# A change to a kernel

A Trainium2 kernel in raw Bass. Each change is traced through the code before it is run; then its result is given, and at the end why.

## The inputs

From the reference program:

~~~python
kernel_name = 'mk_seq_preln_d1_jaxref_r4_edf942'
_drawn_inputs = setup_inputs
def setup_inputs(seed: int=0):
    np.random.seed(seed)
    _w = jnp.asarray
    def _L0_attn_setup():
        import jax, jax.numpy as jnp
        import numpy as np
        import math
        B, S, D = (8, 512, 256)
        def _trunc_normal(key, shape, fan_in, fan_out):
            std = math.sqrt(2.0 / (fan_in + fan_out))
            return jax.random.truncated_normal(key, -3.0, 3.0, shape, jnp.float32) * std
        key = jax.random.key(seed)
        kx, kq, kk, kv, ko = jax.random.split(key, 5)
        return {'in_features': jax.random.normal(kx, (B, S, D), jnp.float32), 'Wq': _trunc_normal(kq, (D, D), D, D), 'Wk': _trunc_normal(kk, (D, D), D, D), 'Wv': _trunc_normal(kv, (D, D), D, D), 'Wo': _trunc_normal(ko, (D, D), D, D)}
    _L0_attn_in = _L0_attn_setup()
    def _L0_ffn_setup():
        import jax, jax.numpy as jnp
        import numpy as np
        E = 8
        D = 256
        H = 512
        TOP_K = 2
        key = jax.random.key(seed)
        k_x, k_g, k_w1, k_w2 = jax.random.split(key, 4)
        B, S = (4, 512)
        inp = {'input': jax.random.normal(k_x, (B, S, D), dtype=jnp.float32), 'Wg': jax.random.normal(k_g, (D, E), dtype=jnp.float32) * 0.02, 'W1': jax.random.normal(k_w1, (E, D, H), dtype=jnp.float32) * 0.02, 'b1': jnp.zeros((E, H), dtype=jnp.float32), 'W2': jax.random.normal(k_w2, (E, H, D), dtype=jnp.float32) * 0.02, 'b2': jnp.zeros((E, D), dtype=jnp.float32)}
        return inp
    _L0_ffn_in = _L0_ffn_setup()
    _d = {'L0_attn_in_features': _L0_attn_in['in_features'], 'L0_attn_Wq': _L0_attn_in['Wq'], 'L0_attn_Wk': _L0_attn_in['Wk'], 'L0_attn_Wv': _L0_attn_in['Wv'], 'L0_attn_Wo': _L0_attn_in['Wo'], 'L0_ffn_Wg': _L0_ffn_in['Wg'], 'L0_ffn_W1': _L0_ffn_in['W1'], 'L0_ffn_b1': _L0_ffn_in['b1'], 'L0_ffn_W2': _L0_ffn_in['W2'], 'L0_ffn_b2': _L0_ffn_in['b2']}
    _x0 = _d['L0_attn_in_features']
    _d['L0_attn_in_features'] = jax.random.normal(jax.random.fold_in(jax.random.key(seed), 1), (1, 4096, 256), dtype=_x0.dtype)
    del _x0
    return _d
def setup_inputs(seed=0):
    import zlib
    import numpy as np
    out = dict(_drawn_inputs(seed))
    spreads = {'L0_ffn_b1': (0.0, 0.365), 'L0_ffn_b2': (0.0, 0.1)}
    factors = {}
    for name, (base, spread) in spreads.items():
        noise = np.random.default_rng([zlib.crc32(name.encode()), seed]).standard_normal(out[name].shape)
        drawn = base * np.exp(spread * noise) if base else spread * noise
        out[name] = jnp.asarray(drawn.astype(out[name].dtype))
    for name, factor in factors.items():
        out[name] = (out[name] * factor).astype(out[name].dtype)
    return out
~~~

## The kernel

This version passes the check below. Parts that the changes do not touch are left out, as marked.

~~~python
from contextlib import ExitStack
import numpy as np
import concourse.bass as bass
from concourse import mybir
F32, F32R, I32, U32 = (mybir.dt.float32, mybir.dt.float32r, mybir.dt.int32, mybir.dt.uint32)
ALU, ACT, AX = mybir.AluOpType, mybir.ActivationFunctionType, mybir.AxisListType
BF16 = mybir.dt.bfloat16
P = 128
S, D, E, H = 4096, 256, 8, 512
DC, HC = D // P, H // P
NT = S // P
NP2 = NT // 2
SCALE = 1.0 / float(np.sqrt(D))
EPS = 1e-5
LOW = -3.0e38
REGION = S + P
ZERO_TILE = E * REGION
ROW = D + 4
C_TOK, C_E1, C_GD, C_G2 = D, D + 1, D + 2, D + 3
E_BITS = E.bit_length() - 1
FU = 8
FT = 2 * S // P + E - 1
TAB = 11
NA = 40
RA = NA // FU
assert NA <= 4 * (TAB + 1) - (E - 1) and NA % FU == 0
FR = FT // FU
REST = FT - FR * FU
FTP = (FR + 1) * FU
# ... lines 30 to 38 stand in the diff
RING = SLOTS * 4 * P
UNITS = [(b, i) for b in ORDER for i in range(b + 1)]
PLACE = [k for k, b in enumerate(ORDER) for _ in range(b + 1)]
NU = len(UNITS)
def first(k):
    return PLACE.index(k)
def last(k):
    return first(k) + ORDER[k]
def pair_of(u):
# ... lines 48 to 54 stand in the diff
        if k <= BIG:
            products.append(max(scores[last(k)] + LEAD, products[-1] + 1 if products else 0))
        else:
            products.append(products[-1] + 1)
    for u in reversed(range(last(BIG) + 1, NU)):
        k = PLACE[u]
        scores[u] = products[first(k)] - LEAD - 1 - (last(k) - u)
        if u + 1 < NU:
            scores[u] = min(scores[u], scores[u + 1] - 1)
    assert all(a < b for a, b in zip(scores, scores[1:]))
    return scores, products
SC_STEP, PV_STEP = steps_of_units()
STEPS = PV_STEP[-1] + 1
# ... lines 68 to 86 stand in the diff
    holder, slot, held = [None] * SLOTS, [], []
    for u in range(NU):
        ready = [k for k in range(SLOTS) if free[k] <= SC_STEP[u] and (holder[k] is None or free[k] < SC_STEP[u])]
        k = max(ready, key=lambda k: (NU - 17 <= u < NU - 5 and k in range(10, 14), k))
        slot.append(k)
        held.append(holder[k])
        holder[k], free[k] = u, PV_STEP[u]
    return slot, held, holder
SLOT, HELD, LAST_IN = ring_slots()
def products_until(byte0, byte1):
    size = 4 * 4 * P
    return max(LAST_IN[k] + 1 for k in range(byte0 // size, min((byte1 - 1) // size, SLOTS - 1) + 1))
W_LAST = [max(u for u in range(NU) if pair_of(u) // 2 == e) for e in range(E)]
W1_WAIT, W2_WAIT = 3, 4
def weight_jobs(steps, apart):
    jobs = [(e, E - 1, steps[E - 1] + n * apart) for n, e in enumerate((0, 1, E - 1))]
    return jobs + [(e, e, steps[e]) for e in reversed(range(PARKED, E - 1))]
PARKED = 2
W1_FREE = [max(SC_STEP[W_LAST[e]], V_STEP[-1]) + 1 for e in range(E)]
W2_FREE = [PV_STEP[W_LAST[e]] + 1 for e in range(E)]
W1_JOBS, W2_JOBS = weight_jobs(W1_FREE, 8), [(e, e, W2_FREE[e]) for e in reversed(range(E))]
W2_LATE = 2
W1_STEP, W2_STEP = ([step for _, _, step in jobs] for jobs in (W1_JOBS, W2_JOBS))
assert all(a < b for jobs in (W1_STEP, W2_STEP) for a, b in zip(jobs, jobs[1:]))
assert W1_STEP[-1] + W1_WAIT < END and W2_STEP[-1 - W2_LATE] + W2_WAIT + 1 < END and R_STEP[-1] + 1 < END
ROW_STEP = max(COPY_STEP, SC_STEP[-1]) + 1
ROWS_STEP = STEPS - 4
CHOOSE_TURN, MASK_TURN, STATS_TURN, SCALE_TURN = (3, 12), (2, 11), (4, 9), (4, 10)
RANK_TURN, NORM_TURN, SLOTS_TURN, SCATTER_TURN = (6, 16), (7, 16), (8, 17), (9, 18)
TAB_TURN, TAB_PS_TURN, TAB_COPY_TURN = 18, 22, 23
OPEN = 3
def moe_block(nc, x, wq, wk, wv, wo, wg, w1, b1, w2, b2, out):
    xg = nc.dram_tensor("xg_rows", (ZERO_TILE + SPARE * P, ROW), F32, kind="Internal").ap()
    w1_parts = [nc.dram_tensor(f"w1_{n}_parts", (PARKED, P, 4 * D), F32R, kind="Internal").ap() for n in ("hi", "lo")]
    x_tiles = x[0].rearrange("(n p) d -> p n d", p=P)
    out_tiles = out.rearrange("(n p) d -> p n d", p=P)
    es = ExitStack()
    with es:
        def sb(name, shape, dt=F32, stack=es):
            return stack.enter_context(nc.sbuf_tensor(name, shape, dt))
        def sem(name):
            return es.enter_context(nc.semaphore(name))
        ident = sb("ident", [P, P])
        ones_e = sb("ones_e", [P, E])
        upper = sb("upper", [P, P], BF16)
        ones_h = sb("ones_h", [P, P], BF16)
# ... lines 133 to 231 left out
        assert FX_AFTER <= NU - 4
# ... lines 233 to 235 left out
        ps_o = [ps[:, 6:8, 0:VW] if k > BIG and (k - BIG) % 2 else ps[:, 3:5, 0:VW] for k in range(NP2)]
        ps_x, ps_v, ps_r = ps[:, 5, :], ps[:, 6:8, 0:WW], ps[:, 7, :]
        ps_table = [ps[:, 5, :], ps_r]
        in_x = [BIG <= k < NP2 - 2 for k in range(NP2)]
# ... lines 240 to 265 left out
        x1_eps, x1_scaled, x2_ready, logit_ready = map(sem, ("x1_eps", "x1_scaled", "x2_ready", "logit_ready"))
        top_chain, top_ready, hot_chain, hot_ready = map(sem, ("top_chain", "top_ready", "hot_chain", "hot_ready"))
        gap_ready, ex_ready, rank_ps, slot_chain, slots_ready = map(
            sem, ("gap_ready", "ex_ready", "rank_ps", "slot_chain", "slots_ready"))
# ... lines 270 to 288 left out
        def at_step(steps, s):
            return [n for n, at_s in enumerate(steps) if at_s == s]
# ... lines 291 to 298 left out
        def toks(j):
            p = SEQ[j]
# ... lines 301 to 303 left out
        def word_registers(eng):
            return [eng.alloc_register(f"{w}_word_{eng.engine.name}") for w in ("last", "next")]
# ... lines 306 to 319 left out
        def _(sp):
            def load_x(j):
                p = SEQ[j]
                sp.dma_start(x_at(j), x_tiles[:, 2 * p:2 * p + 2, :]).then_inc(x_loaded[j], 16)
            def load_residual(k):
                b = ORDER[k]
# ... lines 326 to 329 left out
            def store_x1(k):
                b = ORDER[k]
# ... lines 332 to 358 left out
            for n, w in enumerate((wq, wk, wv, wo)):
# ... lines 360 to 365 left out
            for s in range(END):
                for k in at_step(OUT_STEP, s):
                    store_x1(k)
                for n in at_step(W1_STEP, s):
                    load_w1(n)
                for n in at_step(W2_STEP, s):
                    load_w2(n)
                for n in at_step(W1_STEP[:PARKED], s - W1_WAIT - 2):
                    park_w1(n)
                if s == PV_STEP[B1_AFTER]:
                    sp.wait_ge(pv_done, B1_AFTER)
                    sp.dma_start(b1_sb[:], b1[None, :, :].to_broadcast([P, E, H])).then_inc(fb_loaded, 16)
                if s == PV_STEP[B2_AFTER]:
                    sp.wait_ge(pv_done, B2_AFTER)
                    sp.dma_start(b2_sb[:], b2[None, :, :].to_broadcast([P, E, D])).then_inc(fb_loaded, 16)
                if s == ROW_STEP:
# ... lines 382 to 385 left out
                    sp.wait_ge(scores_ps, NU)
                    for u in range(FU):
                        load_rows(u, u)
                for k in at_step(R_STEP, s - 1):
# ... lines 390 to 426 left out
        def _(pe):
# ... lines 428 to 448 left out
            def values(j):
                p = SEQ[j]
# ... lines 451 to 460 left out
            def queries(k):
                j = AT[ORDER[k]]
                pe.wait_ge(xt_done, j + 1)
                take(x_bank, (q_done, k + 1))
                for m in range(DC):
                    col = slice(m * P, (m + 1) * P)
                    ins = three(ps_x[:, m * 2 * P:(m + 1) * 2 * P],
                                [((wa_hi[:, c, col], wa_lo[:, c, col]), (xt_hi[:, c, toks(j)], xt_lo[:, c, toks(j)]))
                                 for c in range(DC)])
                ins.then_inc(q_ps, 1)
            def scores(u):
                (b, i), k = UNITS[u], PLACE[u]
                if i == 0:
                    pe.wait_ge(q_done, k + 1)
                if k <= BIG:
                    pe.wait_ge(xt_done, AT[pair_of(u)] + 1)
                if u >= 2:
                    pe.wait_ge(scores_saved, u - 1)
                for a in range(2):
                    kt = 2 * pair_of(u) + a
                    keys = slice(kt * P, (kt + 1) * P)
                    q0 = P if i == 0 and a == 1 else 0
                    ins = three(ps_s[:, u % 2, a * 2 * P:(a + 1) * 2 * P - q0],
                                [((xt_hi[:, c, keys], xt_lo[:, c, keys]),
                                  (q_hi[:, k % 2, c, q0:2 * P], q_lo[:, k % 2, c, q0:2 * P])) for c in range(DC)])
                ins.then_inc(scores_ps, 1)
            def transpose_rows(t, u, early):
                pe.wait_ge(xf_loaded[u], 16 * (t // FU + 1) if isinstance(t, int) else 16 * early)
                if isinstance(t, int) and t == 0:
                    pe.wait_ge(max_all_done, NP2)
                else:
                    pe.wait_ge(fx_done, t)
                for c in range(DC):
                    ins = nc.tensor.transpose(f_x[:, c * P:(c + 1) * P], xf[:, u, c * P:(c + 1) * P], ident[:])
                ins.then_inc(fx_ps, 1)
            def transpose_max(k):
                pe.wait_ge(block_max_done, k + 1)
                if k > 0:
                    pe.wait_ge(max_all_done, k)
                for j in range(2):
                    ins = nc.tensor.transpose(ps_m[:, j * P:(j + 1) * P], block_max[:, j * P:(j + 1) * P], ident[:])
                ins.then_inc(max_t_ps, 1)
            def spread_max(k):
                pe.wait_ge(q_max_done, k + 1)
                for j in range(2):
                    ins = nc.tensor.transpose(ps_m[:, (2 + j) * P:(3 + j) * P],
                                              q_max[:, j:j + 1].to_broadcast([P, P]), ident[:])
                ins.then_inc(max_all_ps, 1)
            def weigh_values(u):
                (b, i), k = UNITS[u], PLACE[u]
# ... lines 511 to 520 stand in the diff
                        parts = [(2 * b, 0)] if j == 0 else [(2 * b, P), (2 * b + 1, 2 * P)]
                    else:
                        parts = [(2 * pair_of(u) + a, a * 2 * P + j * P) for a in range(2)]
                    for n, (kt, col) in enumerate(parts):
                        hi, lo = p_hi[:, u % 2, col:col + P], ring_lo[:, SLOT[u], col:col + P]
                        end = i == b and n == len(parts) - 1
                        nc.tensor.matmul(ps_o[k][:, j], hi, v_hi[:, kt], start=i == 0 and n == 0, stop=False,
                                         skip_group_check=True)
                        nc.tensor.matmul(ps_o[k][:, j, 0:VL], hi, v_lo[:, kt], start=False, stop=False,
                                         skip_group_check=True)
                        ins = nc.tensor.matmul(ps_o[k][:, j], lo, v_hi[:, kt], start=False, stop=end,
                                               skip_group_check=True)
                ins.then_inc(pv_done, 1)
            def rank(k):
                pe.wait_ge(hot_ready, k + 1)
                take(x_bank if in_x[k] else r_bank, (slots_ready, k + 1))
                flat = lambda m: m[:].rearrange("p k e -> p (k e)")
                nc.tensor.matmul(ps_rank[k], upper[:], flat(mask), start=True, stop=False)
                nc.tensor.matmul(ps_rank[k], ones_h[:], flat(base_row), start=False, stop=False)
                nc.tensor.matmul(ps_rank[k], ones_h[:], flat(cums), start=False, stop=True).then_inc(rank_ps, 1)
            def count_rows(n, k):
                pe.wait_ge(hot_ready, k + 1)
                take(x_bank if in_x[k] else r_bank, None)
                nc.tensor.matmul(ps_count[n], ones_h[:], base_row[:, 0], start=True, stop=False)
                nc.tensor.matmul(ps_count[n], ones_h[:], cums[:, 1], start=False, stop=False)
                nc.tensor.matmul(ps_count[n], ones_h[:], mask[:, 1], start=False, stop=True).then_inc(counts_ps, 1)
            def spread_tables(n):
                pe.wait_ge(tab_c_ready, n + 1)
                take(r_bank if n else x_bank, (tab_ready, n + 1))
                for k in range(3):
                    nc.tensor.transpose(ps_tab[n][:, k], tab_c[:, k:k + 1].to_broadcast([P, P]), ident[:])
                nc.tensor.matmul(ps_word[n], tab_cb[:].to_broadcast([P, P]), word_of[:], start=True, stop=True
                                 ).then_inc(tab_ps, 1)
            pe.wait_ge(consts_ready, 1)
            pe.wait_ge(wqk_loaded, 32)
            for ic in range(DC):
                for oc in range(DC):
                    ins = nc.tensor.matmul(ps_a[:, ic * D:(ic + 1) * D], raw[:, 0, oc, ic * P:(ic + 1) * P],
                                           raw[:, 1, oc, :], start=(oc == 0), stop=(oc == DC - 1))
            ins.then_inc(wstage_ps, 1)
            pe.wait_ge(wg_loaded, 16)
            for c in range(DC):
                ins = nc.tensor.matmul(ps_mean[:, 0:E], mean_of, wg_sb[:, c], start=c == 0, stop=c == DC - 1)
            ins.then_inc(wg_mean_ps, 1)
            pe.wait_ge(wvo_loaded, 32)
            for oc in range(DC):
                for cc in range(DC):
                    ins = nc.tensor.transpose(ps_wot[:, oc * D + cc * P:oc * D + (cc + 1) * P],
                                              raw[:, 3, cc, oc * P:(oc + 1) * P], ident[:])
            ins.then_inc(wstage_ps, 1)
            pe.wait_ge(wg_c_ready, 1)
            for oc in range(DC):
                for cc in range(DC):
                    ins = nc.tensor.matmul(ps_wog[:, oc * E:(oc + 1) * E], raw[:, 3, cc, oc * P:(oc + 1) * P],
                                           wg_c[:, cc], start=(cc == 0), stop=(cc == DC - 1))
            ins.then_inc(wog_ps, 1)
            transpose_x(0, ps_x)
            transpose_x(1, ps_r)
            pe.wait_ge(wstage_sb, 2)
            for dc in range(DC):
                for oc in range(DC):
                    ins = nc.tensor.matmul(ps_b[:, dc * D:(dc + 1) * D], raw[:, 2, oc, dc * P:(dc + 1) * P],
                                           wot[:, oc, :], start=(oc == 0), stop=(oc == DC - 1))
            pe.wait_ge(wog_ready, 1)
            for dc in range(DC):
                for oc in range(DC):
                    ins = nc.tensor.matmul(ps_wbg[:, dc * E:(dc + 1) * E], raw[:, 2, oc, dc * P:(dc + 1) * P],
                                           wog[:, oc], start=(oc == 0), stop=(oc == DC - 1))
            ins.then_inc(wstage_ps, 1)
            x_bank[0], r_bank[0] = (xt_done, 1), (xt_done, 2)
# ... lines 591 to 597 stand in the diff
                for p in at_step(Q_STEP, s):
# ... lines 599 to 610 stand in the diff
                if s in PV_AT:
                    weigh_values(PV_AT[s])
                for k in at_step(R_STEP, s):
                    if k == TAB:
                        count_rows(0, k)
                    rank(k)
                if s == ROWS_STEP:
                    transpose_rows(0, 0, 1)
                if s == ROWS_STEP + 2:
                    transpose_rows(1, 1, 1)
            def up(t, u, e):
                pe.wait_ge(fx_done, t + 1)
                if not (isinstance(t, int) and t < 2):
                    pe.wait_ge(h_done, t - 1)
                w = lambda m, c: m[:, c, bass.ds(e, 1), :].rearrange("p a n -> p (a n)")
                three(ps[:, u % 2, :], [((fx_hi[:, u % 2, c], fx_lo[:, u % 2, c]), (w(w1_hi, c), w(w1_lo, c)))
                                        for c in range(DC)]).then_inc(h_ps, 1)
            def down(t, u, e):
                pe.wait_ge(ht_done, t + 1)
                if not (isinstance(t, int) and t < 2):
                    pe.wait_ge(y_biased, t - 1)
                w = lambda m, c: m[:, bass.ds(e, 1), c * D:(c + 1) * D].rearrange("p a n -> p (a n)")
                three(f_y[:, u % 2], [((ht_hi[:, u % 2, c], ht_lo[:, u % 2, c]), (w(w2_hi, c), w(w2_lo, c)))
                                              for c in range(HC)]).then_inc(y_ps, 1)
            def transpose_h(t, u):
                pe.wait_ge(h_done, t + 1)
                if isinstance(t, int) and t == 1:
                    pe.wait_ge(logit_ready, NP2)
                if not (isinstance(t, int) and t < 2):
                    pe.wait_ge(ht_done, t - 1)
                for c in range(HC):
                    ins = nc.tensor.transpose(f_h[:, u % 2, c * P:(c + 1) * P], h_sb[:, u % 2, c * P:(c + 1) * P], ident[:])
                ins.then_inc(ht_ps, 1)
            pe.wait_ge(slots_ready, NP2 - 2)
            if x_bank[0] is not None:
                pe.wait_ge(*x_bank[0])
            pe.wait_ge(scores_saved, NU)
            pe.wait_ge(w1_done, E)
            for e in range(PARKED):
                pe.wait_ge(w1_back[e], 32)
            def turn(t, u, r):
                up(t, u, expert(words, u))
                if not (isinstance(t, int) and t in (0, FT - 1)):
                    transpose_rows(t + 1, (u + 1) % FU, r + 1 if u < FU - 1 else r + 2)
                if isinstance(t, int) and t == RANK_TURN[0]:
                    rank(NP2 - 2)
# ... lines 657 to 661 left out
                if not (isinstance(t, int) and t < 2):
                    if isinstance(t, int) and t == 2:
                        pe.wait_ge(w2_done, E)
                        pe.wait_ge(logit_ready, NP2)
# ... lines 666 to 699 left out
        def _(act):
# ... lines 701 to 710 left out
            def v_high(j):
                p = SEQ[j]
# ... lines 713 to 716 left out
            def q_high(k):
                act.wait_ge(q_ps, k + 1)
                copy(q_hi[:, k % 2], to3(ps_x, 2 * P)).then_inc(q_hi_done, 1)
# ... lines 720 to 724 left out
            def save_max(k):
                act.wait_ge(max_all_ps, k + 1)
                if k > 0:
                    act.wait_ge(shifted, last(k - 1) + 1)
# ... lines 729 to 737 left out
            def x2_normalise(k):
                act.wait_ge(x1_scaled, k + 1)
                for a in range(2):
                    if k >= 2:
                        act.wait_ge(scattered[2 * (k % 2) + a], 32 * (k // 2))
                    nc.scalar.activation(rows[:, 2 * (k % 2) + a, 0:D], x1[:, k % 2, a], ACT.Identity,
                                         bias=x1_bias[:, a:a + 1], scale=x1_rstd[:, a:a + 1]).then_inc(x2_ready, 1)
            def gate_exp(k):
                act.wait_ge(gap_ready, k + 1)
                act.wait_ge(x1_scaled, k + 1)
                if k > 0:
                    act.wait_ge(row_ready, k)
                for a in range(2):
                    ins = nc.scalar.activation(ex[:, a:a + 1], top_gap[:, a:a + 1], ACT.Exp, scale=x1_rstd[:, a:a + 1])
                ins.then_inc(ex_ready, 1)
            def w1_high(n):
                e, place, _ = W1_JOBS[n]
                act.wait_ge(w1_loaded[n], 16)
                copy(w1_hi[:, :, place], w1_lo[:, :, place].bitcast(F32)).then_inc(w1_hi_done, 1)
            def fx_high(t, u):
                act.wait_ge(fx_ps, t + 1)
                if not (isinstance(t, int) and t < 2):
                    act.wait_ge(h_ps, t - 1)
                copy(fx_hi[:, u % 2].rearrange("p c n -> p (c n)"), f_x).then_inc(fx_hi_done, 1)
            def w2_high(n):
                e, place, _ = W2_JOBS[n]
                act.wait_ge(w2_loaded[n], 16)
                copy(w2_hi[:, place, 0:HC * D], w2_lo[:, place, 0:HC * D].bitcast(F32)).then_inc(w2_hi_done, 1)
            act.dma_start(wg_sb[:], wg.rearrange("(c p) e -> p c e", p=P)).then_inc(wg_loaded, 16)
            for j in range(2):
                act.dma_start(x_at(j), x_tiles[:, 2 * SEQ[j]:2 * SEQ[j] + 2, :]).then_inc(x_loaded[j], 16)
            normalise(0)
            normalise(1)
            act.wait_ge(wstage_ps, 1)
            copy(wa_hi[:].rearrange("p c n -> p (c n)"), ps_a).then_inc(wstage_hi, 1)
            act.wait_ge(wstage_ps, 2)
            copy(wot.rearrange("p c n -> p (c n)"), ps_wot).then_inc(wstage_sb, 1)
            act.wait_ge(wog_ps, 1)
            copy(wog[:].rearrange("p c e -> p (c e)"), ps_wog).then_inc(wog_ready, 1)
            xt_high(0, ps_x)
            xt_high(1, ps_r)
            act.wait_ge(wstage_ps, 3)
            copy(wb_hi[:, :, D:VL], to3(ps_wbg, E))
            copy(wb_hi[:, :, VL:WW], wg_c[:])
            copy(wb_hi[:, :, 0:D], to3(ps_b, D)).then_inc(wstage_hi, 1)
            act.wait_ge(consts_ready, 1)
            normalise(2)
# ... lines 785 to 791 stand in the diff
            for s in range(END):
                for j in at_step(V_STEP, s):
                    v_high(j)
                for k in at_step(Q_STEP, s):
                    q_high(k)
                for k in at_step(MAX_STEP, s - 1):
                    save_max(k)
                u = unit_ahead(s, LOW_AHEAD)
                if u is not None:
                    p_high(u)
                if s in SC_AT:
                    save_scores(SC_AT[s])
                for j in at_step(T_STEP, s):
                    xt_high(j, ps_x)
                u = unit_ahead(s, EXP_AHEAD)
                if u is not None:
                    exps(u)
# ... lines 809 to 815 stand in the diff
                for n in at_step(W2_STEP[:E - W2_LATE], s - W2_WAIT):
                    w2_high(n)
                if s == ROWS_STEP:
                    fx_high(0, 0)
                if s == ROWS_STEP + 2:
                    fx_high(1, 1)
            def ht_high(t, u):
                act.wait_ge(ht_ps, t + 1)
                if not (isinstance(t, int) and t < 2):
                    act.wait_ge(y_ps, t - 1)
                nc.scalar.activation(ht_hi[:, u % 2].rearrange("p c n -> p (c n)"), f_h[:, u % 2], ACT.Relu
                                     ).then_inc(ht_hi_done, 1)
            def y_gated(t, u):
                act.wait_ge(y_biased, t + 1)
                act.wait_ge(gate_ready, t + 1)
                if not (isinstance(t, int) and t < FU):
                    act.wait_ge(adds_in_order, t - FU + 2)
                nc.scalar.activation(y_sb[:, u], y_b[:, u % 2], ACT.Copy, scale=gate[:, u:u + 1]).then_inc(y_done, 1)
            def turn(t, u):
                if not (isinstance(t, int) and t in (0, FT - 1)):
                    fx_high(t + 1, (u + 1) % FU)
                for n in range(2):
                    if isinstance(t, int) and t == NORM_TURN[n]:
                        x2_normalise(NP2 - 2 + n)
                        gate_exp(NP2 - 2 + n)
                ht_high(t, u)
                if isinstance(t, int) and t < W2_LATE:
                    w2_high(E - W2_LATE + t)
                if not (isinstance(t, int) and t < 2):
                    y_gated(t - 2, (u - 2) % FU)
            for u in range(FU):
                turn(u, u)
            for r in range(1, OPEN):
                for u in range(FU):
                    turn(r * FU + u, u)
            with act.Fori(OPEN, FR) as r:
                for u in range(FU):
                    turn(r * FU + u, u)
            for u in range(REST):
                turn(FR * FU + u, u)
            for t in (FT - 2, FT - 1):
                y_gated(t, t % FU)
        @block.vector
        def _(dve):
            V = nc.vector
            def low(dst, src, high):
                return V.tensor_tensor(dst, src, high.bitcast(F32), ALU.subtract)
# ... lines 863 to 876 left out
            def v_low(j):
                p = SEQ[j]
                dve.wait_ge(v_hi_done, j + 1)
                low(v_lo[:, 2 * p:2 * p + 2], ps_v[:, :, 0:VL], v_hi[:, 2 * p:2 * p + 2, 0:VL]).then_inc(v_done, 1)
            def q_low(k):
                dve.wait_ge(q_hi_done, k + 1)
                low(q_lo[:, k % 2], to3(ps_x, 2 * P), q_hi[:, k % 2]).then_inc(q_done, 1)
            def running_max(u):
                (b, i), k = UNITS[u], PLACE[u]
                dve.wait_ge(scores_saved, u + 1)
                quarters = lambda n: slot(u)[:, n * P:n * P + 2 * P]
                if i == 0:
                    ends = ring[:, SLOT[u]].rearrange("p (k n) -> p k n", n=2 * P)[:, :, 0:P]
                    V.tensor_tensor(ends, ends, causal[:, None, :].to_broadcast([P, 2, P]), ALU.add
                                    ).then_inc(masked, 1)
                    dve.wait_ge(masked, k + 1)
                    if k > 0:
                        dve.wait_ge(max_chain, u)
                        dve.wait_ge(max_t_ps, k)
                        apart(dve)
                    ins = V.tensor_tensor(to3(block_max[:], P),
                                          to3(slot(u)[:, 0:2 * P], P), ends, ALU.max)
                else:
                    dve.wait_ge(max_chain, u)
                    so_far = block_max[:, None, :].to_broadcast([P, 2, 2 * P]) if i == 1 else pair_max[:]
                    ins = V.tensor_tensor(pair_max[:], to3(slot(u), 2 * P), so_far, ALU.max)
                ins.then_inc(max_chain, 1)
                if i == b:
                    dve.wait_ge(max_chain, u + 1)
                    if b == 0:
                        dve.sem_inc(block_max_done, 1)
                    else:
                        apart(dve)
                        V.tensor_tensor(block_max[:], pair_max[:, 0], pair_max[:, 1], ALU.max).then_inc(block_max_done, 1)
            def max_of_queries(k):
                dve.wait_ge(max_t_ps, k + 1)
                V.tensor_reduce(q_max[:], to3(ps_m[:, 0:2 * P], P), AX.X, ALU.max).then_inc(q_max_done, 1)
            def shift(u):
                (b, i), k = UNITS[u], PLACE[u]
                if i == 0:
                    dve.wait_ge(max_all_done, k + 1)
                    dve.wait_ge(block_max_done, k + 1)
                    apart(dve)
                    m = max_all[:]
                    V.tensor_tensor(slot(u)[:, 0:2 * P], slot(u)[:, 0:2 * P], m, ALU.subtract)
                    ins = V.tensor_tensor(slot(u)[:, 2 * P:3 * P], slot(u)[:, 2 * P:3 * P], m[:, P:2 * P],
                                          ALU.subtract)
                else:
                    m = max_all[:, None, :].to_broadcast([P, 2, 2 * P])
                    ins = V.tensor_tensor(to3(slot(u), 2 * P), to3(slot(u), 2 * P), m, ALU.subtract)
                ins.then_inc(shifted, 1)
            def p_low(u):
                dve.wait_ge(p_hi_done, u + 1)
                low(ring_lo[:, SLOT[u], 0:width(u)], slot(u), p_hi[:, u % 2, 0:width(u)]).then_inc(p_done, 1)
            def attention_out(k):
                b = ORDER[k]
                dve.wait_ge(pv_done, last(k) + 1)
                V.reciprocal(inv_sum[:], ps_o[k][:, :, VL:VL + 1]).then_inc(inv_done, 1)
                dve.wait_ge(inv_done, k + 1)
                dve.wait_ge(res_loaded[k % 2], 16 * (k // 2 + 1))
                apart(dve)
                for a in range(2):
                    V.scalar_tensor_tensor(x1[:, k % 2, a], ps_o[k][:, a, 0:D], inv_sum[:, a], x1[:, k % 2, a], ALU.mult,
                                           ALU.add).then_inc(x1_done, 1)
                for a in range(2):
                    ins = V.scalar_tensor_tensor(logit[:, k % 2, a], ps_o[k][:, a, D:VL], inv_sum[:, a],
                                                 x_logit[:, 2 * b + a], ALU.mult, ALU.add)
                ins.then_inc(logit_ready, 1)
            def x1_statistics(k):
                for a in range(2):
                    dve.wait_ge(x1_done, 2 * k + a + 1)
                    V.bn_stats(stat2[:, a], x1[:, k % 2, a]).then_inc(x1_stats1, 1)
                dve.wait_ge(x1_stats1, 2 * k + 2)
                if k > 0:
                    dve.wait_ge(x1_scaled, k)
                apart(dve)
                for a in range(2):
                    ins = V.bn_aggr(mv2[:, a], stat2[:, a])
                ins.then_inc(x1_stats, 1)
            def choose(n):
                dve.wait_ge(logit_ready, n + 1)
                if n > 0:
                    dve.wait_ge(hot_ready, n)
                    dve.wait_ge(row_ready, n)
                apart(dve)
                for k in range(2):
                    ins = V.max(top[:, k], logit[:, n % 2, k])
                ins.then_inc(top_chain, 1)
                dve.wait_ge(top_chain, 3 * n + 1)
                apart(dve)
                for k in range(2):
                    ins = V.max_index(top_i[:, k], top[:, k], logit[:, n % 2, k])
                ins.then_inc(top_chain, 1)
                V.tensor_tensor(top_gap[:], top[:, :, 1], top[:, :, 0], ALU.subtract).then_inc(gap_ready, 1)
                dve.wait_ge(top_chain, 3 * n + 2)
                apart(dve)
                V.tensor_copy(top_f[:], top_i[:, :, 0:2]).then_inc(top_chain, 1)
                dve.wait_ge(top_chain, 3 * n + 3)
                apart(dve)
                V.tensor_tensor(hot[:], iota_e[:, None, None, :].to_broadcast([P, 2, 2, E]),
                                top_f[:, :, :, None].to_broadcast([P, 2, 2, E]), ALU.is_equal).then_inc(top_ready, 1)
            def slots(b):
                dve.wait_ge(rank_ps, b + 1)
                dve.wait_ge(ex_ready, b + 1)
                if b > 0:
                    dve.wait_ge(row_ready, b)
# ... lines 983 to 988 left out
                V.reciprocal(den[:, 1], den[:, 0]).then_inc(slots_ready, 1)
# ... lines 990 to 1028 left out
                link(V.tensor_tensor_scan(full[:, 1], ones_e[:], cnt[:, 3], 0.0, ALU.mult, ALU.add))
            def second_experts():
                link(V.tensor_tensor(cnt[:, 0], done[:, 1:E + 1], done[:, 0:E], ALU.subtract))
                link(V.tensor_tensor(cnt[:, 1], cnt[:, 0], cnt[:, 3], ALU.subtract))
                link(V.tensor_scalar(cnt[:, 2], cnt[:, 1], float(P), float(REGION), ALU.mult, ALU.add))
                link(V.tensor_scalar(past[:, 0], full[:, 1], iota_p[:, 0:1], None, ALU.is_le))
                link(V.tensor_reduce(tab_c[:, 3:4], past[:, 0], AX.X, ALU.add))
                V.tensor_scalar(tab_c[:, 0:1], tab_c[:, 3:4], E - 1.0, None, ALU.min)
                link(V.tensor_scalar(tab_cb[:], tab_c[:, 3:4], E - 1.0, None, ALU.min))
            def second_rows():
                link(V.tensor_tensor(past[:, 1], past[:, 0], cnt[:, 2], ALU.mult))
                link(V.tensor_reduce(tab_c[:, 3:4], past[:, 1], AX.X, ALU.add))
                link(V.scalar_tensor_tensor(tab_c[:, 2:3], done[:, 0:1], float(P), tab_c[:, 3:4], ALU.mult, ALU.add))
                link(V.tensor_tensor(tab_c[:, 1:2], tab_c[:, 2:3], iota_p[:, 1:2], ALU.add))
                link(V.tensor_tensor(past[:, 1], past[:, 0], cnt[:, 3], ALU.mult))
                link(V.tensor_reduce(tab_c[:, 3:4], past[:, 1, 0:E - 1], AX.X, ALU.add))
                V.tensor_scalar(tab_c[:, 2:3], tab_c[:, 3:4], float(NA), None, ALU.add).then_inc(tab_c_ready, 1)
            def w1_low(n):
                e, place, _ = W1_JOBS[n]
                dve.wait_ge(w1_hi_done, n + 1)
                low(w1_lo[:, :, place], w1_lo[:, :, place].bitcast(F32), w1_hi[:, :, place]).then_inc(w1_done, 1)
            def fx_low(t, u):
                dve.wait_ge(fx_hi_done, t + 1)
                low(fx_lo[:, u % 2].rearrange("p c n -> p (c n)"), f_x,
                    fx_hi[:, u % 2].rearrange("p c n -> p (c n)")).then_inc(fx_done, 1)
            def w2_low(n):
                e, place, _ = W2_JOBS[n]
                dve.wait_ge(w2_hi_done, n + 1)
                low(w2_lo[:, place, 0:HC * D], w2_lo[:, place, 0:HC * D].bitcast(F32), w2_hi[:, place, 0:HC * D]
                    ).then_inc(w2_done, 1)
            x_statistics(0)
            x_statistics(1)
            dve.wait_ge(wg_loaded, 16)
            dve.wait_ge(wg_mean_ps, 1)
            V.tensor_tensor(wg_c[:], wg_sb[:], ps_mean[:, None, 0:E].to_broadcast([P, DC, E]), ALU.subtract
                            ).then_inc(wg_c_ready, 1)
            x_statistics(2)
            x_statistics(3)
            dve.wait_ge(wstage_hi, 1)
            low(wa_lo[:].rearrange("p c n -> p (c n)"), ps_a, wa_hi[:].rearrange("p c n -> p (c n)")
                ).then_inc(wstage_sb, 1)
            xt_low(0, ps_x)
            xt_low(1, ps_r)
            dve.wait_ge(wstage_hi, 2)
            low(wb_lo[:, :, D:VL], to3(ps_wbg, E), wb_hi[:, :, D:VL])
            low(wb_lo[:, :, VL:WW], wg_c[:], wb_hi[:, :, VL:WW])
# ... lines 1075 to 1081 stand in the diff
                            ).then_inc(digit_ready, 1)
            dve.wait_ge(digit_ready, 2)
            apart(dve)
            V.tensor_reduce(word_f, digit, AX.X, ALU.add).then_inc(digit_ready, 1)
            dve.wait_ge(digit_ready, 3)
            apart(dve)
            V.tensor_copy(word_of[:], word_f).then_inc(digit_ready, 1)
            for s in range(END):
                for k in at_step(R_STEP, s - 1):
                    slots(k)
                    if k == TAB:
                        first_table()
                if s == COPY_STEP:
                    copy_tables(0)
                for j in at_step(V_STEP, s):
                    v_low(j)
                for k in at_step(Q_STEP, s):
                    q_low(k)
                for k in at_step(MAX_STEP, s):
                    max_of_queries(k)
                u = unit_ahead(s, LOW_AHEAD)
                if u is not None:
                    p_low(u)
                u = unit_ahead(s, SUB_AHEAD)
                if u is not None:
                    shift(u)
                if s in SC_AT:
                    running_max(SC_AT[s])
                for j in at_step(T_STEP, s):
                    xt_low(j, ps_x)
                for j in at_step(X_STEP, s):
                    x_statistics(j)
                for k in at_step(OUT_STEP, s):
                    attention_out(k)
                for k in at_step(STAT_STEP, s):
                    x1_statistics(k)
                for k in at_step(L_STEP, s):
                    choose(k)
                for n in at_step(W1_STEP, s - W1_WAIT):
                    w1_low(n)
                for n in at_step(W2_STEP[:E - W2_LATE], s - W2_WAIT - 1):
                    w2_low(n)
                if s == ROWS_STEP:
                    fx_low(0, 0)
                if s == ROWS_STEP + 2:
                    fx_low(1, 1)
# ... lines 1128 to 1216 left out
        def _(pool):
# ... lines 1218 to 1297 left out
            def prepare_rows(b):
                pool.wait_ge(slots_ready, b + 1)
# ... lines 1300 to 1306 left out
                G.tensor_copy(pair[:, :, C_TOK:C_TOK + 1].bitcast(I32),
                              tok_ids[:, 2 * ORDER[b]:2 * ORDER[b] + 2, None])
# ... lines 1309 to 1325 left out
            for s in range(END):
                for e in at_step(W1_FREE[:PARKED], s):
                    fetch_w1(e)
                for b in at_step(STAT_STEP, s):
                    x1_scale(b)
                for b in at_step(L_STEP, s):
                    masks(b)
                for j in at_step(X_STEP, s):
                    x_scale(j)
                for b in at_step(R_STEP, s - 1):
# ... lines 1336 to 1381 left out
~~~

## The check

Each version is built for the chip and then run in the instruction-level simulator with its race detector on. The run must end, and the outputs must be finite and agree with the reference within bounds. A version can fail by a data race, a semaphore race, a deadlock, NaN or inf, wrong values, a read of memory that it has not written, or a refusal by the build. The simulator fills memory that was never written with NaN and refuses most reads of bytes that still belong to an earlier tile.

## Change 1, to the kernel above

~~~diff
--- before.py
+++ after.py
@@ -30,9 +30,9 @@
 SPARE = FTP - 2 * S // P
 OUT_ROWS = S + (1 + SPARE) * P
 VW, VL, WW = D + E + 2, D + E, D + 2 * E
-ORDER = (0, 1) + tuple(range(NP2 - 1, 1, -1))
+ORDER = (15, 14, 13, 1, 12, 11, 0) + tuple(range(10, 1, -1))
 BIG = ORDER.index(NP2 - 1)
-SEQ = (0, 1, NP2 - 1) + tuple(range(2, NP2 - 1))
+SEQ = (NP2 - 1,) + tuple(range(NP2 - 1))
 AT = {p: j for j, p in enumerate(SEQ)}
 LEAD, SUB_AHEAD, EXP_AHEAD, LOW_AHEAD = 5, 3, 2, 1
 SLOTS = 21
@@ -48,7 +48,7 @@
     b, i = UNITS[u]
     return b if i == 0 else i - 1 if PLACE[u] <= BIG else b - i
 def steps_of_units():
-    scores = [u if PLACE[u] < BIG else u + 2 for u in range(NU)]
+    scores = list(range(NU))
     products = []
     for u in range(NU):
         k = PLACE[u]
@@ -68,19 +68,21 @@
 END = STEPS
 PV_AT = {s: u for u, s in enumerate(PV_STEP)}
 SC_AT = {s: u for u, s in enumerate(SC_STEP)}
-T_STEP = [None, None, 0] + [p + 4 for p in range(2, NP2 - 1)]
-V_STEP = [None, 1, 3, 8, 9, 10, 11, 13, 14, 15, 16, 18, 19, 20, 21, 23]
-X_STEP = [None] * 4 + [s - 5 for s in T_STEP[4:]]
+T_STEP = [None, None] + [j - 2 for j in range(2, NP2)]
+V_STEP = [None, 1, 2, 3, 5, 6, 7, 9, 10, 11, 13, 14, 15, 16, 17, 18]
+X_STEP = [None] * 4 + [s - 2 for s in T_STEP[4:]]
 MAX_STEP = [PV_STEP[first(k)] - 4 for k in range(NP2)]
 OUT_STEP = [PV_STEP[last(k)] + 1 for k in range(NP2 - 1)]
-STAT_STEP = [8, 12] + [s + 1 for s in OUT_STEP[BIG:NP2 - 2]]
-L_STEP = [8, 14] + [s + 1 for s in OUT_STEP[BIG:NP2 - 2]]
-X2_STEP = [10, 15] + [s + 2 for s in OUT_STEP[BIG:NP2 - 2]]
-R_STEP = [11, 16] + [s + 3 for s in OUT_STEP[BIG:NP2 - 2]]
+def routed(behind, behind_small):
+    return [s + (behind_small if ORDER[k] < 2 else behind) for k, s in enumerate(OUT_STEP[:NP2 - 2])]
+STAT_STEP = routed(1, 4)
+L_STEP = routed(1, 4)
+X2_STEP = routed(2, 5)
+R_STEP = routed(3, 6)
 COPY_STEP = R_STEP[TAB] + 3
-Q_STEP = [None, None, 2, 20] + [next(s for s in range(SC_STEP[first(k - 1)] + 1, STEPS) if s - 1 not in R_STEP)
-                                for k in range(BIG + 2, NP2)]
-assert all(Q_STEP[k] < SC_STEP[first(k)] - 1 for k in range(BIG + 2, NP2))
+Q_STEP = [None, 14] + [next(s for s in range(SC_STEP[first(k - 1)] + (ORDER[k - 1] > 1), STEPS) if s - 1 not in R_STEP)
+                        for k in range(2, NP2)]
+assert all(Q_STEP[k] < SC_STEP[first(k)] for k in range(1, NP2))
 def ring_slots():
     free = [(-1 if T_STEP[k] is None else T_STEP[k]) + 1 if k < NP2 else 0 if k < SLOTS - 2 else V_STEP[-1]
             for k in range(SLOTS)]
@@ -511,10 +513,10 @@
                 if k <= BIG:
                     pe.wait_ge(v_done, AT[pair_of(u)] + 1)
                 if i == 0:
-                    pe.wait_ge(logit_ready, k if k <= BIG else k - 1)
-                    if k == BIG + 1:
+                    if k > 1:
+                        pe.wait_ge(logit_ready, k - 1)
+                    if k == 1:
                         pe.wait_ge(v_done, NP2)
-                        pe.wait_ge(slots_ready, BIG)
                 pe.wait_ge(p_done, u + 1)
                 for j in range(2):
                     if i == 0:
@@ -591,7 +593,6 @@
             queries(0)
             pe.wait_ge(wstage_sb, 3)
             values(0)
-            queries(1)
             for s in range(END):
                 for p in at_step(V_STEP, s):
                     values(p)
@@ -599,12 +600,12 @@
                     queries(p)
                 if s == COPY_STEP:
                     spread_tables(0)
+                for k in at_step(MAX_STEP, s - 1):
+                    spread_max(k)
                 if s in SC_AT:
                     scores(SC_AT[s])
                 for k in at_step(MAX_STEP, s):
                     transpose_max(k)
-                for k in at_step(MAX_STEP, s - 1):
-                    spread_max(k)
                 for j in at_step(T_STEP, s):
                     take(x_bank, (xt_done, j + 1))
                     transpose_x(j, ps_x)
@@ -785,7 +786,6 @@
             normalise(3)
             q_high(0)
             v_high(0)
-            q_high(1)
             act.wait_ge(dump_ready, 16)
             act.wait_ge(digit_ready, 4)
             copy(v_hi[:, :, VL:VW], one_zero[:, None, :].to_broadcast([P, NT, 2]))
@@ -809,7 +809,7 @@
                 for b in at_step(X2_STEP, s):
                     x2_normalise(b)
                     gate_exp(b)
-                for j in at_step(X_STEP, s - 3):
+                for j in at_step(X_STEP, s - 1):
                     normalise(j)
                 for n in at_step(W1_STEP, s - W1_WAIT):
                     w1_high(n)
@@ -1075,7 +1075,6 @@
             low(wb_lo[:, :, 0:D], to3(ps_b, D), wb_hi[:, :, 0:D]).then_inc(wstage_sb, 1)
             q_low(0)
             v_low(0)
-            q_low(1)
             dve.wait_ge(consts_ready, 1)
             dve.wait_ge(digit_ready, 1)
             V.tensor_tensor(digit, digit, ident[:, 0:FTP].rearrange("p (r u) -> p r u", u=FU), ALU.mult
~~~

### Trace

1. Hunks in order.
 - `ORDER`, `SEQ`: block 15 comes first, blocks 1 and 0 sit between 13/12 and 11/10; `BIG` becomes 0 and input order is 15, 0..14.
 - `steps_of_units`: score steps start as `range(NU)`.
 - Step tables: `T_STEP`, `V_STEP`, `X_STEP`, the `routed` lists, `Q_STEP` and its assert. `MAX_STEP` and `OUT_STEP` keep their formulas.
 - `weigh_values`: waits on `logit_ready`, `v_done`; the wait on `slots_ready` is dropped.
 - `queries(1)`, `q_high(1)`, `q_low(1)` leave the prologue (now step 14).
 - PE loop: `spread_max` moves ahead of `scores` and `transpose_max` (`ps_m`).
 - ACT: `normalise` lag goes from 3 to 1.

2. Units. The first units of k = 0..7 (blocks 15,14,13,1,12,11,0,10) are 0,16,31,45,47,60,72,73; NU = 136. For k = 0, `last(0)` = 15, so products[0] = 15 + 5 = 20; each later one adds 1, so PV_STEP[u] = 20 + u and STEPS = 156.
 The reversed loop gives `products[first(k)] - LEAD - 1 - (last(k) - u)` = u + 14 - ORDER[k], capped by the next score less 1.
 - k=1: 16..30. k=2 (13): 32..45. k=4 (12): 49..61. k=3 (block 1) is capped to 47, 48.
 - k=5: 63..74. k=6 (block 0): 76. k=7: 77..87. k=15: 145..147.
 Strictly increasing, so that assert holds.

3. Do the other printed build checks hold?
 - `Q_STEP`: k=1 14 < 16; k=2 17 < 32; k=3 33 < 47; k=4 47 < 49; k=5 50 < 63; k=6 64 < 76; k=7 76 < 77. R_STEP starts 39,54,68,73,83,95,99,107, so s-1 = 46 and 75 are not excluded. The later ones have a whole block of room.
 - Weight jobs: W1 starts 19, 27, 35, 50, 78, and ends at 135; 135 + 3 < 156. W2 for e=2 is at 145; 145 + 4 + 1 < 156. R_STEP[13] = 152, 153 < 156.
 - `ring_slots`: u=0 takes slot 18, u=1 17, u=2 16, u=3 slot 4, u=15 slot 3, u=18 slot 20, u=20 slot 0; u=21 at step 21 finds slot 18 with free = 20 < 21. Later scores lag further behind, so a slot is always ready.
 The `FX_AFTER` assert has its definition left out. No printed refusal is found.

4. Are inputs ready for block 15? `scores(u)` waits `xt_done, AT[pair_of(u)] + 1`; unit i needs j = i, transposed at step i-2. Unit 15 at step 15 needs j=15, step 13. Values: the last V_STEP is 18, before PV step 20. `queries(1)` at 14 needs `xt_done` 16, also done by 13. X_STEP[4] = 0, `normalise(4)` at 1, transpose at 2. Closed.

5. Query buffers: is `q_hi[:, k % 2]` overwritten too early? k=2 at 17, after k=0's last score at 15. k=3 at 33, after 30. k=4 at 47, after k=2's 45. k=7 at 76, after k=5's 74. On PE the later query follows those scores, and `q_high` waits `q_ps`; the skill's TensorE page says matmuls start and complete in program order. Sound.

6. PV banks: ps_o alternates banks 3:5 and 6:8. k=1 uses 6:8 and waits `v_done, NP2`, which covers `ps_v`. k>1 waits `logit_ready, k - 1`, the outcome of `attention_out(k-2)`, last reader of that pair. With BIG = 0, `in_x` is true for k < 14, so those ranks use bank 5; the dropped `slots_ready` wait covered bank-7 ranks that are now gone. Sound as printed.

7. The moved `spread_max`. MAX_STEP[k] = 16 + first(k): 16, 32, 47, 61, 63, 76, 88, 89. At step 89 `transpose_max(7)` waits `max_all_done, 7`, which needs `spread_max(6)`, also in step 89 on PE. The new order issues `spread_max(6)` first, so that pair is safe.

8. But block_max is one buffer. `running_max` at i == 0, k > 0 has `dve.wait_ge(max_t_ps, k)`, so it holds DVE until `transpose_max(k-1)` has completed. Does PE get there? Compare SC_STEP[first(k)] (where DVE waits) with MAX_STEP[k-1] (where PE increments):
 - k=1: 16 against 16. k=2: 32 against 32. k=3: 47 against 47. These meet, as PE issues the transpose in the same step.
 - k=4: 49 against MAX_STEP[3] = 61.
 The equality needs consecutive blocks to shrink by one. After the two-unit block 1 comes block 12, whose thirteen scores must start early, while block 1's maximum is transposed only four steps before its own products.

9. Follow k=4. At DVE step 49, `running_max(47)` waits `max_t_ps` ≥ 4. The first three increments come from `transpose_max(0)`, (1), (2); the fourth is `transpose_max(3)`, issued by PE in step 61. Can PE pass steps 50 to 60 with DVE held?
 By the ahead constants (the body of `unit_ahead` is left out), DVE step 49 does `p_low` for PV step 50, unit 30, before `running_max`. PE step 50, `weigh_values(30)`, waits `p_done, 31` and passes. PE step 51, `weigh_values(31)`, waits `p_done, 32`; `p_low(31)` belongs to DVE step 50, behind the held wait. So PE stops at 51, ten steps short of 61. ACT cannot help: `max_t_ps` is incremented only in `transpose_max`, and `p_done` only in `p_low`. DVE waits for PE and PE for DVE: a cycle.

10. Could DVE pass by other means? The wait at i == 0 is unconditional for k > 0, and the extra `p_low` lead needed (unit 40 for PE step 60) is about ten steps against LOW_AHEAD = 1. The same gap returns at k=7: 77 against 88.

11. Weighing. The build checks, buffers and early waits printed above hold. The DVE/PE cycle occurs on every schedule, after 49 steps. A race earlier in the unseen lines is possible but nothing printed shows one. The forecast is that the run stops with DVE in `running_max(47)` on `max_t_ps` and PE in `weigh_values(31)` on `p_done`.

Verdict before the run: it deadlocks (chance of passing: 4 in 100).

### Result

The version deadlocked.

~~~text
DeadlockException: Deadlock detected!
simulate(): machine quiescent with 41 timeline(s) still parked — deadlock:
  core 0 I-100: parked on SemWait { wait: SyncWait { sync_type: semaphore, id: 156, ant_name: Some("x1_done"), wait_mode: sem_ge_imm, wait_value: Some(4), wait_reg: None }, receive_overhead_ns: 0 }
  core 0 I-10930: parked on SemWait { wait: SyncWait { sync_type: semaphore, id: 150, ant_name: Some("shifted"), wait_mode: sem_ge_imm, wait_value: Some(34), wait_reg: None }, receive_overhead_ns: 8 }
  core 0 I-12907: parked on SemWait { wait: SyncWait { sync_type: semaphore, id: 146, ant_name: Some("max_t_ps"), wait_mode: sem_ge_imm, wait_value: Some(4), wait_reg: None }, receive_overhead_ns: 11 }
  core 0 I-16300: parked on SemWait { wait: SyncWait { sync_type: semaphore, id: 158, ant_name: Some("x1_stats"), wait_mode: sem_ge_imm, wait_value: Some(2), wait_reg: None }, receive_overhead_ns: 8 }
  core 0 I-2830: parked on SemWait { wait: SyncWait { sync_type: semaphore, id: 153, ant_name: Some("p_done"), wait_mode: sem_ge_imm, wait_value: Some(32), wait_reg: None }, receive_overhead_ns: 29 }
[cut]
~~~

## Trying a fix

Step 9 found this cycle: the cut message's `max_t_ps` 4 is `running_max(47)`, and `p_done` 32 is `weigh_values(31)`. Repair `MAX_STEP` after both small blocks, but keep spreading late: `save_max(3)` needs `shifted` 45, so moving everything would deadlock too.

~~~diff
--- before.py
+++ after.py
@@ -72,5 +72,6 @@
 V_STEP = [None, 1, 2, 3, 5, 6, 7, 9, 10, 11, 13, 14, 15, 16, 17, 18]
 X_STEP = [None] * 4 + [s - 2 for s in T_STEP[4:]]
-MAX_STEP = [PV_STEP[first(k)] - 4 for k in range(NP2)]
+SPREAD_STEP = [PV_STEP[first(k)] - 3 for k in range(NP2)]
+MAX_STEP = [min(SPREAD_STEP[k] - 1, SC_STEP[first(k + 1)] if k + 1 < NP2 else END) for k in range(NP2)]
 OUT_STEP = [PV_STEP[last(k)] + 1 for k in range(NP2 - 1)]
 def routed(behind, behind_small):
@@ -601,5 +602,5 @@
                 if s == COPY_STEP:
                     spread_tables(0)
-                for k in at_step(MAX_STEP, s - 1):
+                for k in at_step(SPREAD_STEP, s):
                     spread_max(k)
                 if s in SC_AT:
@@ -795,5 +796,5 @@
                 for k in at_step(Q_STEP, s):
                     q_high(k)
-                for k in at_step(MAX_STEP, s - 1):
+                for k in at_step(SPREAD_STEP, s):
                     save_max(k)
                 u = unit_ahead(s, LOW_AHEAD)
~~~

`transpose_max(3)` and `transpose_max(6)` move to steps 49 and 77, where DVE needs them; their spreads stay at 62 and 89. `max_all_done` still protects `ps_m` and `q_max`: saves 2 and 5 come at 48 and 77. Other blocks keep their steps, and no space is added. The main risk is a later fault in left-out routing, residual or table code that the early deadlock hid, so the chance stays below certainty. Chance of passing: 84 in 100.

The patched version failed with a data race.

~~~text
RaceCondition: Single-core race (core 0)
WRITE(inv_sum) without proper synchronization with prior op READ(inv_sum) which is DVE instruction #495, but this WRITE is only synchronized with DVE instructions through #492.
Prior Instruction I-13414 : DVE TensorScalarPtr out=[dt.float32@logit_set+16:[[32, 128], [1, 8]]] in=[dt.float32@ps_set+3328:[[4096, 128], [1, 8]], dt.float32@inv_sum_set:[[2, 128], [1, 1]], dt.float32@x_logit_set+176:[[256, 128], [1, 8]]] op0=AluOpType.mult reverse0=False op1=AluOpType.add reverse1=False apply_transpose=False is_tensor_scalar_addr=False is_scalar_tensor_tensor=True is_tensor_tensor_scan=False negate_second_output=False 
Current Instruction I-13423 : DVE Reciprocal wait:S[pv_done]>=73 out=[dt.float32@inv_sum_set:[[2, 128], [1, 2]]] in=[dt.float32@ps_set+1800:[[4096, 128], [512, 2]]]  update:S[inv_done]++1
~~~

### A second try, on top of the first

The first deadlock is gone; the run got past the `max_t_ps` waits after both small blocks and shows a race it hid. The earlier READ, I-13414, is the last logit operation of `attention_out(5)`: its `x_logit` offset 176 is 22 * 8, so block 11. The WRITE, I-13423, is the `V.reciprocal` of `attention_out(6)`, since `pv_done` 73 is `last(6)` + 1. The new `ORDER` puts one-unit block 0 after block 11, so `OUT_STEP` is 92 and then 93. In step 93 `attention_out(6)` precedes `choose(5)`, whose `logit_ready` wait used to come between the two. Nothing else orders the write of `inv_sum` behind the read of #495. The repair can supply that order before the reciprocal. A wait on `logit_ready` for k counts the previous block's last read, and does so for every neighbouring pair.

~~~diff
--- before.py
+++ after.py
@@ -933,4 +933,6 @@
                 b = ORDER[k]
                 dve.wait_ge(pv_done, last(k) + 1)
+                if k > 0:
+                    dve.wait_ge(logit_ready, k)
                 V.reciprocal(inv_sum[:], ps_o[k][:, :, VL:VL + 1]).then_inc(inv_done, 1)
                 dve.wait_ge(inv_done, k + 1)
~~~

At k = 6 the wait needs six increments of `logit_ready`, all from `attention_out(0)` to (5), already issued on the same engine, so it cannot deadlock. It covers every read of `inv_sum`. `stat2` looks safe too: `choose(5)` waits on operations issued after `bn_aggr` before `x1_statistics(6)` at step 97. No space is added. Left-out code of Pool and the later routing may still hold a fault that this race hid. Chance of passing: 80 in 100.

The patched version passed the check.

The run confirms both patches together on the simulator; the patched version was not run on a chip. They cure both faults, and `ORDER` stays as the change set it. No run tested the `logit_ready` wait alone. By the printed step tables, within the step loop it adds order only at k = 6. For every other k from 1 to 14, `choose(k-1)` already stands before `attention_out(k)`; the call for k = 15 is in left-out lines. The second try calls I-13414 the last logit operation of `attention_out(5)`, which is wrong: `x_logit` offset 176 is 22 * 8, with 22 = 2 * 11 + 0, so it is the first of the two, for `a` = 0. The increment of `logit_ready` is on the second, which DVE issues after it, so the wait covers both reads. No further place to mend shows in the printed lines.

## Why change 1 failed

Rule, from the code: within each in-order queue, the transpose for k-1 must be reachable before PE needs a `p_low` issued after `running_max(first(k))`. Before the change `ORDER` put blocks 0 and 1 first: block 15's first unit was at step 5, the transpose before it at step 3, and later blocks shrink by one.

Second rule: `inv_sum` is one buffer, so its next write must be ordered after the last read by the block before. Before the change, PE's wait for `logit_ready` k gave that order for k up to `BIG`, through `pv_done`. For the later blocks in the step loop, each at least three units long, `choose(k-1)` ran on DVE in between. The change left PE's wait at k - 1 and set one-unit block 0 directly behind block 11.

The `max_t_ps` waits are in the program itself, so a chip would hang too; the Trainium skill's page "Debugging Trainium Hangs" lists an unsatisfiable set of waits as a cause.

The trace in hindsight. Steps 8 and 9 decided the first result: 49 against 61, then PE stopped at `p_done` 32. Step 8 is false in "The equality needs consecutive blocks to shrink by one": at k = 3 block 13 is followed by block 1, and the steps still meet at 47, because the cap lowers the score step. Step 10's second gap, 77 against 88, was never run alone; the patched version removes it, with 77 for both. Step 9 rested on the left-out `unit_ahead`, and the `p_done` and `shifted` waits agree with its reading.

The trace missed the second fault. Step 6 followed the loosened `logit_ready` wait for the PV banks only and did not ask what else it ordered. `OUT_STEP` of 92 and 93 for k = 5 and 6 would have shown two uses of `inv_sum` with no `choose` between them. Had the deadlock not come first, this race would still have failed the version.

To carry over. When blocks are reordered in a schedule built from step tables, compare for each block the step of every wait on a single shared buffer with the step of its increment on the other engine, particularly after a short block. Then check whether the engine that must increment can get there while the waiter is held. Where a wait is loosened, list every buffer that it ordered, those of the waiting engine's partners included.
